# A change to a kernel

A Trainium2 kernel in raw Bass. Each change is traced through the code before it is run; then its result is given, and at the end why.

## The inputs

The reference program's inputs, by name, type and shape:

~~~text
x: float32 [128, 64, 128]
adj: int32 [128, 64, 64]
L0_gnn_W: float32 [128, 128]
L0_gnn_a: float32 [256, 1]
L0_ffn_Wg: float32 [8, 128]
L0_ffn_bg: float32 [8]
L0_ffn_W1: float32 [8, 512, 128]
L0_ffn_b1: float32 [8, 512]
L0_ffn_W2: float32 [8, 128, 512]
L0_ffn_b2: float32 [8, 128]
L1_gnn_weight: float32 [3, 128, 128]
L1_gnn_w_ih: float32 [384, 128]
L1_gnn_w_hh: float32 [384, 128]
L1_gnn_b_ih: float32 [384]
L1_gnn_b_hh: float32 [384]
L1_ffn_gate_w: float32 [128, 16]
L1_ffn_gate_b: float32 [16]
L1_ffn_w1: float32 [16, 128, 256]
L1_ffn_w2: float32 [16, 128, 256]
L1_ffn_w3: float32 [16, 256, 128]
~~~

## The kernel

This version passes the check below. Parts that the changes do not touch are left out, as marked.

~~~python
import concourse.bass as bass
from concourse import mybir
from contextlib import ExitStack
F32 = mybir.dt.float32
BF16 = mybir.dt.bfloat16
I32 = mybir.dt.int32
U32 = mybir.dt.uint32
ALU = mybir.AluOpType
ACT = mybir.ActivationFunctionType
AX = mybir.AxisListType
P = 128
GRAPHS, N, D = 128, 64, 128
TOKENS = GRAPHS * N
NT = TOKENS // P
# ... lines 15 to 24 stand in the diff
E1, H1 = 16, 256
TOPK = 2
LAYERS = 3
REGION = TOKENS + P
ROW = D + 1
class Steps:
    def __init__(self, sem, names):
        self.sem, self.names = sem, names.split()
    def upto(self, name, s):
        return s * len(self.names) + (self.names.index(name) + 1)
def wait(eng, steps, name, s):
    if type(s) is int and s < 0:
        return
    eng.wait_ge(steps.sem, steps.upto(name, s))
def alone(eng, c):
    eng.nop(nofuse=True)
def behind(at, n):
    return type(at.s) is not int or at.s >= n
class At:
    def __init__(self, i, j):
        self.i, self.j = i, j
        self.s = 2 * i + j if type(i) is int else (i * 2 + j if j >= 0 else i * 2 - (-j))
        self.b = j % 2
        k = j // 2
        self.half = i + k if type(i) is int or k >= 0 else i - (-k)
    def back(self, n):
        return self.s - n
def prev(at):
# ... lines 53 to 59 stand in the diff
        def sb(name, shape, dt=F32):
            return ctx.enter_context(nc.sbuf_tensor(name, shape, dt))
        c = Shared()
        c.queue0 = nc.dram_tensor("queue0", (E0 * (REGION + P), ROW), F32, kind="Internal").ap()
        c.queue1 = nc.dram_tensor("queue1", (E1 * (REGION + P), ROW), F32, kind="Internal").ap()
        c.result0 = nc.dram_tensor("result0", (TOPK * TOKENS + 2 * E0 * P, D), F32, kind="Internal").ap()
        c.result1 = nc.dram_tensor("result1", (TOPK * TOKENS + 2 * E1 * P, D), F32, kind="Internal").ap()
        c.x = sb("x_res", [P, NT, D])
        c.ident = sb("ident", [P, P])
        c.before = sb("before", [P, P], BF16)
        c.ones = sb("ones", [P, P], BF16)
        c.iota_e = sb("iota_e", [P, E1 + 1])
        c.region = sb("region", [P, E1 + 1])
        c.carry = sb("carry", [P, E1])
        c.ids = sb("ids", [P, TOPK, NT], I32)
# ... lines 75 to 84 stand in the diff
        c.w_hh = sb("w_hh_sb", [D, 3 * D])
        c.w_agg = sb("w_agg", [D, LAYERS, 3 * D])
        c.b_ih = sb("b_ih_sb", [D, 3])
        c.b_hh = sb("b_hh_sb", [D, 3])
        c.gate1_w = sb("gate1_w_sb", [D, E1])
        c.gate1_b = sb("gate1_b_sb", [P, E1])
        c.filled = ctx.enter_context(nc.semaphore("filled"))
        c.half_made = ctx.enter_context(nc.semaphore("half_made"))
        c.constants_made = ctx.enter_context(nc.semaphore("constants_made"))
        with ExitStack() as stage:
            up = stage.enter_context(nc.sbuf_tensor("w1_sb", [D, E0 * H0], F32))
            down = stage.enter_context(nc.sbuf_tensor("w2_sb", [P, E0 * H0], F32))
            up_b = stage.enter_context(nc.sbuf_tensor("b1_sb", [P, E0 * H0 // P], F32))
            down_b = stage.enter_context(nc.sbuf_tensor("b2_sb", [P, E0 * D], F32))
# ... lines 99 to 104 left out
        with ExitStack() as stage:
            up = stage.enter_context(nc.sbuf_tensor("w12_sb", [D, E1 * 2 * H1], F32))
            down = stage.enter_context(nc.sbuf_tensor("w3_sb", [P, E1 * H1], F32))
            gru_and_routing(nc, c, adj, ((up, w12), (down, w3)))
            experts(nc, c, 1, c.queue1, c.result1, E1, H1 // P, up, down, None, None)
        combine_out(nc, c, out)
class Shared:
    pass
def make_constants(pool, c):
    pool.memset(c.half_neg[:], -0.5).then_inc(c.half_made, 1)
# ... lines 115 to 127 stand in the diff
    pool.wait_ge(c.filled, 2)
    pool.affine_select(out=c.ident[:], in_=c.ident[:], compare_op=ALU.not_equal, fill=1.0,
                       base=0, pattern=[[-1, P]], channel_multiplier=1)
    pool.affine_select(out=c.before[:], in_=c.before[:], compare_op=ALU.is_gt, fill=0.0,
                       base=0, pattern=[[1, P]], channel_multiplier=-1).then_inc(c.constants_made, 1)
    pool.memset(c.pad[:, :, 0:D], 0.0)
    pool.iota(c.pad[:, :, D:ROW].bitcast(I32), pattern=[[P, 2 * E1], [1, 1]],
              base=TOPK * TOKENS, channel_multiplier=1)
# ... lines 136 to 153 left out
        last = v.bn_stats(m.stats[:, t, :], c.x[:, at.s * G + t, :])
# ... lines 155 to 159 left out
        last = v.bn_aggr(m.mv[:, t, :], m.stats[:, t, :])
    last.then_inc(V.sem, 1)
def statistics_3(v, c, m, V, Gs, at):
    wait(v, V, "agg", at.s)
    wait(v, Gs, "shift", at.back(1))
    v.tensor_scalar(m.minus_mean[:], m.mv[:, :, 0], -1.0, None, ALU.mult)
    v.tensor_scalar(m.vare[:], m.mv[:, :, 1], EPS, None, ALU.add).then_inc(V.sem, 1)
def rstd_and_shift(pool, c, m, V, Gs, A, at):
    wait(pool, V, "vare", at.s)
    wait(pool, A, "normed", at.back(1))
    pool.tensor_tensor(m.rstd[:], m.vare[:], c.half_neg[:], ALU.pow).then_inc(Gs.sem, 1)
    wait(pool, Gs, "rstd", at.s)
    pool.tensor_tensor(m.shift[:], m.minus_mean[:], m.rstd[:], ALU.mult).then_inc(Gs.sem, 1)
def normalise(act, c, m, Gs, A, dst, at):
    wait(act, Gs, "shift", at.s)
    for t in range(G):
        last = act.activation(dst[:, t, 0:D], c.x[:, at.s * G + t, :], ACT.Identity,
                              bias=m.shift[:, t:t + 1], scale=m.rstd[:, t:t + 1])
# ... lines 178 to 182 left out
def route_scores(v, r, V, Q, at, experts_n, gate_b):
    s = at.s
    wait(v, Q, "scored", s)
    v.tensor_tensor(r.score[:, :, 0:experts_n], r.ps_score[:, 0:G * experts_n].rearrange("p (t e) -> p t e", t=G),
                    gate_b[:, None, :].to_broadcast([P, G, experts_n]), ALU.add).then_inc(V.sem, 1)
# ... lines 188 to 192 left out
        last = v.max(r.top[b][:, t, :], r.score[:, t, 0:experts_n])
# ... lines 194 to 197 left out
        last = v.max_index(r.where[:, t, :], r.top[b][:, t, :], r.score[:, t, 0:experts_n])
    last.then_inc(V.sem, 1)
def route_hot(v, c, r, V, QR, at, experts_n):
# ... lines 201 to 204 left out
    iota = c.iota_e[:, None, 0:experts_n].to_broadcast([P, G, experts_n])
    for k in range(TOPK):
        v.tensor_tensor(r.hot[k][b][:], iota, bc(r.wheref[:, :, k], experts_n), ALU.is_equal).then_inc(V.sem, 1)
    wait(v, V, "hot1", s)
    wait(v, QR, "ranked", at.back(2))
# ... lines 210 to 213 left out
def route_ranks(v, c, r, V, Q, at, experts_n):
# ... lines 215 to 217 left out
    wait(v, V, "carried", at.back(1))
    v.tensor_tensor(r.rank[:], r.ps_rank[:, 0:G * experts_n].rearrange("p (t e) -> p t e", t=G),
                    carry[:, None, :].to_broadcast([P, G, experts_n]), ALU.add).then_inc(V.sem, 1)
    wait(v, V, "ranked", s)
    v.tensor_tensor(carry, r.ps_rank[:, G * experts_n:(G + 1) * experts_n], carry, ALU.add).then_inc(V.sem, 1)
    for k in range(TOPK):
        v.tensor_tensor(r.pick[k][:], r.hot[k][b][:], r.rank[:], ALU.mult).then_inc(r.picked, 1)
def route_slots(v, r, V, A, at):
    s, b = at.s, at.b
    for k in range(TOPK):
        v.wait_ge(r.picked, s * TOPK + (k + 1))
        v.tensor_reduce(r.slotf[:, k, :], r.pick[k][:], AX.X, ALU.add).then_inc(V.sem, 1)
    wait(v, V, "slot1", s)
    v.tensor_copy(r.slots[b][:], r.slotf[:]).then_inc(V.sem, 1)
    if A:
        wait(v, A, "p1", at.back(1))
    v.tensor_tensor(r.gap[:], r.top[b][:, :, 1], r.top[b][:, :, 0], ALU.subtract).then_inc(V.sem, 1)
def route_vector_3(v, c, r, V, A, at):
    s = at.s
    wait(v, A, "gap_exp", s)
    v.tensor_scalar(r.den[:], r.egap[:], 1.0, None, ALU.add).then_inc(V.sem, 1)
    wait(v, V, "den", s)
    v.reciprocal(c.prob[:, 0, bass.ds(s * G, G)], r.den[:]).then_inc(V.sem, 1)
    wait(v, V, "p0", s)
    v.tensor_tensor(c.prob[:, 1, bass.ds(s * G, G)], r.egap[:], c.prob[:, 0, bass.ds(s * G, G)],
                    ALU.mult).then_inc(V.sem, 1)
def route_tensor(pe, c, r, V, VR, Q, at, experts_n):
    wait(pe, V, "both", at.s)
    wait(pe, VR, "carried", at.back(1))
    for t in range(G + 1):
        cols = r.ps_rank[:, t * experts_n:(t + 1) * experts_n]
# ... lines 249 to 252 left out
def route_buffers(sb, pb, sem, prefix, experts_n):
# ... lines 254 to 259 left out
    r.both = [sb(prefix + f"both{b}", [P, G, experts_n], BF16) for b in range(2)]
# ... lines 261 to 267 left out
    r.rows = [[sb(prefix + f"rows{k}_{b}", [P, G, ROW]) for b in range(2)] for k in range(TOPK)]
# ... lines 269 to 271 left out
def queue_rows(pool, c, r, V, A, queue, at, first=0, last=TOPK * G):
# ... lines 273 to 275 left out
    for k, t in [divmod(m, G) for m in range(first, last)]:
        pool.indirect_dma_start(
            out=queue, out_offset=bass.IndirectOffsetOnAxis(ap=r.slots[at.b][:, k, t:t + 1], axis=0),
            in_=r.rows[k][at.b][:, t, :], in_offset=None).then_inc(r.queued[at.b], 16)
def five_deep(eng, body):
    def step(i, j):
        groups = [At(i, j - lag) for lag in range(5)]
        if type(i) is int:
            groups = [g if 0 <= g.s < NG else None for g in groups]
        body(*groups)
# ... lines 286 to 290 left out
    for n in range(4):
        step(NG // 2, n)
def table_buffers(sb, sem, experts_n):
    b = Shared()
    b.held = sb("t_held", [P, experts_n])
    b.held_i = sb("t_held_i", [P, experts_n], I32)
    b.count_i = sb("t_count_i", [P, experts_n], I32)
    b.count = sb("t_count", [P, experts_n])
# ... lines 299 to 311 stand in the diff
    b.written = sem("t_written")
    b.padded = [sem(f"t_padded{k}") for k in range(2)]
    return b
def tile_table(v, c, b, experts_n):
    count_of = [0]
    def link(instruction):
        count_of[0] += 1
# ... lines 319 to 328 stand in the diff
    link(v.tensor_copy(b.held_i[:], b.held[:]))
    link(v.tensor_scalar(b.count_i[:], b.held_i[:], P.bit_length() - 1, None, ALU.arith_shift_right))
    link(v.tensor_copy(b.count[:], b.count_i[:]))
    link(v.tensor_tensor_scan(b.upto[:, 1:experts_n + 1], b.unit[:], b.count[:], 0.0, ALU.mult, ALU.add))
    link(v.scalar_tensor_tensor(out=b.base[:], in0=b.upto[:], scalar=-float(P),
                                in1=c.region[:, 0:experts_n + 1], op0=ALU.mult, op1=ALU.add))
    link(v.tensor_tensor(b.passed[:], each(b.upto[:, 1:experts_n + 1], experts_n), bc(c.iota_j[:], experts_n),
                         ALU.is_le))
    link(v.tensor_reduce(b.expert[:], b.passed[:], AX.X, ALU.add))
    link(v.tensor_tensor(b.is_it[:], each(c.iota_e[:, 0:experts_n + 1], experts_n + 1),
                         bc(b.expert[:], experts_n + 1), ALU.is_equal))
    link(v.tensor_tensor(b.is_it[:], b.is_it[:], each(b.base[:], experts_n + 1), ALU.mult))
    link(v.tensor_reduce(b.row[:], b.is_it[:], AX.X, ALU.add))
    link(v.scalar_tensor_tensor(out=b.row_i[:], in0=c.iota_j[:], scalar=float(P), in1=b.row[:],
# ... lines 343 to 356 stand in the diff
    eng.dma_start(queue[first:first + per * P, :].rearrange("(u p) r -> p u r", p=P),
                  c.pad[:, experts_n + half * per:experts_n + (half + 1) * per, :]).then_inc(b.padded[half], 16)
    eng.wait_ge(b.carry_made, 1)
    for e in range(half, experts_n, 2):
        at = eng.value_load(c.carry_i[0:1, e:e + 1], min_val=e * REGION, max_val=e * REGION + TOKENS)
        eng.dma_start(queue[bass.ds(at, P), :], c.pad[:, e, :]).then_inc(b.padded[half], 16)
def wait_table(sp, b, experts_n):
    for half in range(2):
        sp.wait_ge(b.padded[half], 16 * (experts_n // 2 + 1))
    sp.wait_ge(b.written, 16 * 2)
def load_share(sp, weights, s, loaded):
    for dst, src in weights:
        share = dst.shape[1] // NG
        sp.dma_start(dst[:, bass.ds(s * share, share)], src[:, bass.ds(s * share, share)]).then_inc(loaded, 16)
def gat_and_routing(nc, c, x, adj, gat_w, gat_wT, gat_a2, gate_w, gate_b, weights, small_weights):
    with ExitStack() as ctx:
        def sb(name, shape, dt=F32):
            return ctx.enter_context(nc.sbuf_tensor("a_" + name, shape, dt))
        def pb(name, shape, dt=F32):
            return ctx.enter_context(nc.psum_tensor("a_" + name, shape, dt))
        def sem(name):
            return ctx.enter_context(nc.semaphore("a_" + name))
# ... lines 379 to 402 left out
        r = route_buffers(sb, pb, sem, "r_", E0)
        table = table_buffers(sb, sem, E0)
        ps_t = pb("ps_t", [P, GN])
        ps_h = pb("ps_h", [P, 2, GN])
# ... lines 407 to 415 left out
        arrived = [sem(f"arrived{b}") for b in range(2)]
# ... lines 417 to 423 left out
        VS = Steps(sem("v_scores"), "ids scores top where wheref hot0 hot1 both")
# ... lines 425 to 433 left out
        def _(sp):
            def load(at, first):
                if not first:
                    sp.wait_ge(arrived[at.b], 32 * at.half)
                    alone(sp, c)
                    wait(sp, VM, "neg", at.back(2))
                    alone(sp, c)
                rows = x[bass.ds(at.s * GN, GN), :]
                sp.dma_start(c.x[:, bass.ds(at.s * G, G), :],
                             rows.rearrange("(t p) d -> p t d", p=P)).then_inc(arrived[at.b], 16)
                sp.dma_start(adj_sb[at.b][:], adj[bass.ds(at.s * GN, GN), :]
                             .rearrange("(t p) d -> p t d", p=P)).then_inc(arrived[at.b], 16)
                if behind(at, 2):
                    load_share(sp, weights, at.back(2), next_loaded)
# ... lines 448 to 466 left out
        def _(pool):
            make_constants(pool, c)
            def body(g0, g1, g2, g3, g4):
                if g4:
                    queue_rows(pool, c, r, VK, AR1, c.queue0, g4, 0, 3)
                if g0:
                    rstd_and_shift(pool, c, norm1, VN1, GN1, AN1, g0)
                if g4:
                    queue_rows(pool, c, r, VK, AR1, c.queue0, g4, 3, 5)
                if g2:
                    rstd_and_shift(pool, c, norm2, VN2, GN2, AN2, g2)
                if g4:
                    queue_rows(pool, c, r, VK, AR1, c.queue0, g4, 5, 8)
            five_deep(pool, body)
        @block.vector
        def _(v):
# ... lines 483 to 489 left out
            def body(g0, g1, g2, g3, g4):
# ... lines 491 to 568 left out
        def _(act):
# ... lines 570 to 572 left out
            def body(g0, g1, g2, g3, g4):
# ... lines 574 to 585 left out
                if g1:
                    wait(act, VA, "centred", g1.s)
                    for q in range(2):
                        rows = slice(q * N, (q + 1) * N)
# ... lines 590 to 617 left out
        def _(pe):
# ... lines 619 to 622 left out
            def body(g0, g1, g2, g3, g4):
# ... lines 624 to 679 left out
def gru_and_routing(nc, c, adj, weights):
    pairs, layers = NG // 2, LAYERS
    with ExitStack() as ctx:
        def sb(name, shape, dt=F32):
            return ctx.enter_context(nc.sbuf_tensor("g_" + name, shape, dt))
        def pb(name, shape, dt=F32):
            return ctx.enter_context(nc.psum_tensor("g_" + name, shape, dt))
        def sem(name):
            return ctx.enter_context(nc.semaphore("g_" + name))
# ... lines 689 to 704 left out
        table = table_buffers(sb, sem, E1)
# ... lines 706 to 715 left out
        arrived = [sem(f"arrived{b}") for b in two]
# ... lines 717 to 727 left out
        QT1, QT2, QT3, QT4 = (Steps(sem(f"q_tail{k}"), n) for k, n in enumerate(("back", "turned", "scored", "ranked")))
# ... lines 729 to 742 left out
        def after(eng, s, u, back=0):
# ... lines 744 to 746 left out
        def after_step(eng, steps, name, u, back=0):
# ... lines 748 to 753 left out
        def _(sp):
            def load(at):
                if type(at.s) is not int or at.s >= 2:
                    sp.wait_ge(arrived[at.b], 32 * at.half)
                    alone(sp, c)
                    wait(sp, VH, "x2", at.back(2))
                    alone(sp, c)
                    wait(sp, VE, "edges", at.back(2))
                    alone(sp, c)
                sp.dma_start(y[at.b][:], results_of(c.result0, at.s)).then_inc(arrived[at.b], 16)
                sp.dma_start(adj_sb[at.b][:], adj[bass.ds(at.s * GN, GN), :]
                             .rearrange("(t p) d -> p t d", p=P)).then_inc(arrived[at.b], 16)
                if behind(at, 2):
                    load_share(sp, weights, at.back(2), next_loaded)
# ... lines 768 to 780 left out
        def _(pool):
            def body(n, has_head, has_run, has_tail):
                late = group(n - 2, 1) if has_tail and (type(n) is not int or n >= 2) else None
                if late:
                    queue_rows(pool, c, r, VK, AT1, c.queue1, late, 0, 4)
                if has_tail:
                    rstd_and_shift(pool, c, tail_norm, VT, GT, AT0, group(n - 1, 0))
                if late:
                    queue_rows(pool, c, r, VK, AT1, c.queue1, late, 4)
                if has_tail:
                    rstd_and_shift(pool, c, tail_norm, VT, GT, AT0, group(n - 1, 1))
                if has_head:
                    rstd_and_shift(pool, c, head_norm, VN, GH, AN, group(n + 1, 0))
                if has_head:
                    rstd_and_shift(pool, c, head_norm, VN, GH, AN, group(n + 1, 1))
                if has_tail:
                    queue_rows(pool, c, r, VK, AT1, c.queue1, group(n - 1, 0))
                if has_tail and not has_run:
                    queue_rows(pool, c, r, VK, AT1, c.queue1, group(n - 1, 1))
            run_steps(pool, body)
        @block.tensor
        def _(pe):
# ... lines 803 to 855 left out
            def body(n, has_head, has_run, has_tail):
# ... lines 857 to 904 left out
        def _(act):
# ... lines 906 to 944 left out
            def body(n, has_head, has_run, has_tail):
                pa = [group(n - 1, b) for b in two] if has_tail else None
                nx = [group(n + 1, b) for b in two] if has_head else None
                order = [(l, b) for l in range(layers) for b in two]
                for k, (l, b) in enumerate(order):
                    if has_run:
                        tok_out(n, l, b)
                    before = (n, *order[k - 1]) if k else (n - 1, *order[-1])
                    if has_run if k else has_tail:
                        gate_z(*before)
                    if k == 5 and has_head and has_run:
                        head(nx[0])
                    if has_run:
                        agg_out(n, l, b)
                    if k == 0 and has_run:
                        head(group(n, 1))
                    if has_run if k else has_tail:
                        new_out(*before)
                    if k == 1 and has_tail and (type(n) is not int or n >= 2):
                        tail_probs(group(n - 2, 1))
                    if k in (2, 3) and has_tail:
                        tail_rows(pa[k - 2])
                    if k in (1, 2) and has_tail:
                        norm_tail(pa[k - 1])
                    if k in (4, 5) and has_head:
                        norm_head(nx[k - 4])
                    if k == 5 and has_tail and not has_head:
                        tail_probs(pa[0])
                    if has_run:
                        gate_r(n, l, b)
                    if k == 5 and has_tail and has_head:
                        tail_probs(pa[0])
                if not has_run and not has_head:
                    tail_probs(pa[1])
                if not has_run and has_head:
                    head(nx[0])
# ... lines 981 to 984 left out
        def _(v):
# ... lines 986 to 989 left out
            def gates_1(n, l, b):
                u = u_of(n, l, b)
                after(v, s_r, u)
                v.scalar_tensor_tensor(out=cand[b][:], in0=ps_hn[b][:], scalar=c.b_hh[:, 2:3], in1=rg[b][:],
                                       op0=ALU.add, op1=ALU.mult).then_inc(VR.sem, 1)
                after_step(v, VR, "reset", u)
                v.tensor_tensor(cand[b][:], ps_n[b][:], cand[b][:], ALU.add).then_inc(VR.sem, 1)
            def gates_2(n, l, b):
# ... lines 998 to 1001 left out
                v.tensor_tensor(rg[b][:], rg[b][:], zg[b][:], ALU.mult).then_inc(VR.sem, 1)
                after_step(v, VR, "scaled", u)
                if l == layers - 1:
                    if type(n) is not int or n >= 1:
                        wait(v, QT1, "back", group(n - 1, b).s)
                v.tensor_tensor(state[l + 1][b][:], rg[b][:], new[b][:], ALU.add).then_inc(VR.sem, 1)
            def add_result(at, k):
                v.wait_ge(arrived[at.b], 32 * at.half + 32)
# ... lines 1010 to 1017 left out
            def make_edges(at):
                v.wait_ge(arrived[at.b], 32 * at.half + 32)
                for q in two:
                    rows = slice(q * N, (q + 1) * N)
# ... lines 1022 to 1024 left out
            def tail_1(at):
                wait(v, QT1, "back", at.s)
                xs = c.x[:, bass.ds(at.s * G, G), :]
                v.tensor_tensor(xs, ps_m[:].rearrange("p (t d) -> p t d", t=G), xs, ALU.add).then_inc(VT.sem, 1)
# ... lines 1029 to 1038 left out
            def body(n, has_head, has_run, has_tail):
                pa = [group(n - 1, b) for b in two] if has_tail else None
                nx = [group(n + 1, b) for b in two] if has_head else None
                for k, (l, b) in enumerate([(l, b) for l in range(layers) for b in two]):
                    if k in (0, 1) and has_tail:
                        tail_1(pa[k])
                    if k == 5 and has_tail and not has_head:
                        route_vector_2(v, c, r, VK, AT2, QT4, pa[1], E1)
                    if has_run:
                        gates_1(n, l, b)
                    if k in (0, 1) and has_tail:
                        tail_2(pa[k])
                        tail_ids(pa[k])
                    if k == 3 and has_tail and not has_run:
                        route_vector_2(v, c, r, VK, AT2, QT4, pa[0], E1)
                    if k in (2, 3) and has_tail:
                        route_vector(v, c, r, VS, QT3, pa[k - 2], E1, c.gate1_b[:], QT4)
                    if k == 4 and has_tail and has_run:
                        route_vector_2(v, c, r, VK, AT2, QT4, pa[0], E1)
                    if k in (4, 5) and has_head:
                        make_edges(nx[k - 4])
                    if k == 5 and has_tail and has_head:
                        route_vector_2(v, c, r, VK, AT2, QT4, pa[1], E1)
                    if has_run:
                        gates_2(n, l, b)
                    if k in (0, 1) and has_head:
                        add_result(nx[0], k)
                    if k == 2 and has_head:
                        head_stats(nx[0])
                        add_result(nx[1], 0)
                    if k == 3 and has_head:
                        add_result(nx[1], 1)
# ... lines 1071 to 1087 stand in the diff
        def pb(name, shape, dt=F32):
# ... lines 1089 to 1256 stand in the diff
                                  scalar=c.prob[:, k, bass.ds(tile, 1)], in1=c.x[:, tile, :],
                                  op0=ALU.mult, op1=ALU.add)
def results_of(result, s):
    return result[bass.ds(s * (TOPK * GN), TOPK * GN), :].rearrange("(t p k) d -> p t k d", p=P, k=TOPK)
def combine_out(nc, c, out):
    buffers = 4
    with ExitStack() as ctx:
        def sem(name):
            return ctx.enter_context(nc.semaphore("o_" + name))
        y = [ctx.enter_context(nc.sbuf_tensor(f"o_y{b}", [P, G, TOPK, D], F32)) for b in range(buffers)]
        arrived = [sem(f"arrived{b}") for b in range(buffers)]
# ... lines 1268 to 1270 left out
        def _(sp):
            def load(s, b):
                sp.dma_start(y[b][:], results_of(c.result1, s)).then_inc(arrived[b], 16)
            def store(s):
                sp.wait_ge(added, s + 1)
                alone(sp, c)
                sp.dma_start(out[bass.ds(s * GN, GN), :].rearrange("(t p) d -> p t d", p=P),
                             c.x[:, bass.ds(s * G, G), :]).then_inc(stored, 16)
# ... lines 1279 to 1288 left out
        def _(act):
            with act.Fori(0, NG // buffers) as i:
                for b in range(buffers):
                    act.wait_ge(arrived[b], (i + 1) * 16)
                    for t in range(G):
                        last = act.activation(y[b][:, t, 1, :], y[b][:, t, 1, :], ACT.Copy,
                                              scale=c.prob[:, 1, bass.ds((i * buffers + b) * G + t, 1)])
                    last.then_inc(scaled, 1)
        @block.vector
        def _(v):
            with v.Fori(0, NG // buffers) as i:
                for b in range(buffers):
                    s = i * buffers + b
                    v.wait_ge(arrived[b], (i + 1) * 16)
# ... lines 1303 to 1308 left out
                    v.tensor_tensor(xs, y[b][:, :, 1, :], xs, ALU.add).then_inc(added, 1)
# ... lines 1310 to 1348 left out
~~~

## The check

Each version is built for the chip and then run in the instruction-level simulator with its race detector on. The run must end, and the outputs must be finite and agree with the reference within bounds. A version can fail by a data race, a semaphore race, a deadlock, NaN or inf, wrong values, a read of memory that it has not written, or a refusal by the build. The simulator fills memory that was never written with NaN and refuses most reads of bytes that still belong to an earlier tile.

## Change 1, to the kernel above

~~~diff
--- before.py
+++ after.py
@@ -15,10 +15,10 @@
 G = 4
 NG = NT // G
 GN = G * P
+PAIR = 2
 UNROLL = 8
 PACK, BITS = 4, 4
-SPAN = PACK + UNROLL
-WORDS = 4
+LEAD = 2
 NEG = -9.0e15
 EPS = 1e-5
 E0, H0 = 8, 512
@@ -53,7 +53,9 @@
     return At(at.i, at.j - 1)
 def tiles_of(experts):
     most = (TOKENS * TOPK - experts) // P + experts
-    return -(-most // UNROLL) * UNROLL
+    return -(-most // 8) * 8
+def words_of(experts):
+    return tiles_of(experts) // PACK
 def program(nc, x, adj, gat_w, gat_wT, gat_a2, gate0_w, gate0_b, w1, b1, w2, b2,
             gnn_wT, w_ihT, w_hhT, b_ih, b_hh, gate1_w, gate1_b, w12, w3, out):
     with ExitStack() as ctx:
@@ -75,10 +77,10 @@
         c.prob = sb("prob", [P, TOPK, NT])
         c.half_neg = sb("half_neg", [P, G])
         c.pad = sb("pad", [P, 2 * E1, ROW])
-        c.iota_j = sb("iota_j", [P, SPAN])
-        c.digit = sb("digit", [P, SPAN])
+        c.iota_j = sb("iota_j", [P, PACK])
+        c.digit = sb("digit", [P, PACK])
         c.tile_row = sb("tile_row", [1, tiles_of(E1)], I32)
-        c.tile_experts = sb("tile_experts", [1, tiles_of(E1) // UNROLL + 1, WORDS], I32)
+        c.tile_words = sb("tile_words", [1, LEAD + words_of(E1) + PACK], I32)
         c.carry_i = sb("carry_i", [1, E1], I32)
         c.gnn_w = sb("gnn_w", [D, LAYERS * D])
         c.w_ih = sb("w_ih_sb", [D, 3 * D])
@@ -115,13 +117,14 @@
     pool.memset(c.ident[:], 0.0).then_inc(c.filled, 1)
     pool.memset(c.before[:], 1.0).then_inc(c.filled, 1)
     pool.memset(c.ones[:], 1.0)
-    for q in range(SPAN):
-        pool.memset(c.digit[:, q:q + 1], float(1 << (BITS * (q % PACK))))
+    for q in range(PACK):
+        pool.memset(c.digit[:, q:q + 1], float(1 << (BITS * q)))
+    pool.memset(c.tile_words[:], 0)
     pool.iota(c.iota_e[:], pattern=[[1, E1 + 1]], base=0, channel_multiplier=0,
               allow_small_or_imprecise_dtypes=True)
     pool.iota(c.region[:], pattern=[[REGION, E1 + 1]], base=0, channel_multiplier=0,
               allow_small_or_imprecise_dtypes=True)
-    pool.iota(c.iota_j[:], pattern=[[1, SPAN]], base=-PACK, channel_multiplier=UNROLL,
+    pool.iota(c.iota_j[:], pattern=[[1, PACK]], base=0, channel_multiplier=PACK,
               allow_small_or_imprecise_dtypes=True)
     for k in range(TOPK):
         pool.iota(c.ids[:, k, :], pattern=[[TOPK * P, NT]], base=k, channel_multiplier=TOPK)
@@ -299,13 +302,13 @@
     b.unit = sb("t_unit", [P, experts_n])
     b.upto = sb("t_upto", [P, experts_n + 1])
     b.base = sb("t_base", [P, experts_n + 1])
-    b.passed = sb("t_passed", [P, SPAN, experts_n])
-    b.is_it = sb("t_is_it", [P, SPAN, experts_n + 1])
-    b.expert = sb("t_expert", [P, SPAN])
-    b.row = sb("t_row", [P, SPAN])
-    b.row_i = sb("t_row_i", [P, SPAN], I32)
-    b.word = sb("t_word", [P, SPAN // PACK])
-    b.word_i = sb("t_word_i", [P, WORDS], I32)
+    b.passed = sb("t_passed", [P, PACK, experts_n])
+    b.is_it = sb("t_is_it", [P, PACK, experts_n + 1])
+    b.expert = sb("t_expert", [P, PACK])
+    b.row = sb("t_row", [P, PACK])
+    b.row_i = sb("t_row_i", [P, PACK], I32)
+    b.word = sb("t_word", [P, 1])
+    b.word_i = sb("t_word_i", [P, 1], I32)
     b.carry_made = sem("t_carry_made")
     b.made = sem("t_made")
     b.step = sem("t_step")
@@ -319,10 +322,9 @@
         instruction.then_inc(b.step, 1)
         v.wait_ge(b.step, count_of[0])
     def each(ap, n):
-        return ap[:, None, :].to_broadcast([P, SPAN, n])
+        return ap[:, None, :].to_broadcast([P, PACK, n])
     v.tensor_copy(c.carry_i[0:1, 0:experts_n], c.carry[0:1, 0:experts_n]).then_inc(b.carry_made, 1)
     v.memset(b.unit[:], 1.0)
-    v.memset(b.word_i[:], 0)
     v.memset(b.upto[:, 0:1], 0.0)
     link(v.scalar_tensor_tensor(out=b.held[:], in0=c.carry[:, 0:experts_n], scalar=float(P - 1),
                                 in1=c.region[:, 0:experts_n], op0=ALU.add, op1=ALU.subtract))
@@ -343,14 +345,15 @@
                                 op0=ALU.mult, op1=ALU.add))
     link(v.tensor_scalar(b.expert[:], b.expert[:], float(experts_n - 1), None, ALU.min))
     link(v.tensor_tensor(b.expert[:], b.expert[:], c.digit[:], ALU.mult))
-    link(v.tensor_reduce(b.word[:], b.expert[:].rearrange("p (w q) -> p w q", q=PACK), AX.X, ALU.add))
-    v.tensor_copy(b.word_i[:, 0:SPAN // PACK], b.word[:]).then_inc(b.made, 1)
+    link(v.tensor_reduce(b.word[:], b.expert[:], AX.X, ALU.add))
+    v.tensor_copy(b.word_i[:], b.word[:]).then_inc(b.made, 1)
 def write_table(eng, c, b, experts_n):
-    rounds = tiles_of(experts_n) // UNROLL
+    words = words_of(experts_n)
     eng.wait_ge(b.made, 1)
-    eng.dma_start(c.tile_row[0:1, 0:rounds * UNROLL].rearrange("o (i k) -> o i k", k=UNROLL),
-                  b.row_i[0:rounds, PACK:SPAN]).then_inc(b.written, 16)
-    eng.dma_start(c.tile_experts[0:1, 0:rounds + 1, :], b.word_i[0:rounds + 1, :]).then_inc(b.written, 16)
+    eng.dma_start(c.tile_row[0:1, 0:words * PACK].rearrange("o (w q) -> o w q", q=PACK),
+                  b.row_i[0:words, :]).then_inc(b.written, 16)
+    eng.dma_start(c.tile_words[0:1, LEAD:LEAD + words].rearrange("o (w q) -> o w q", q=1),
+                  b.word_i[0:words, :]).then_inc(b.written, 16)
 def pad_queues(eng, c, b, queue, experts_n, half):
     per = experts_n // 2
     first = experts_n * REGION + half * per * P
@@ -1071,17 +1074,18 @@
                         head_stats(nx[1])
             run_steps(v, body)
             tile_table(v, c, table, E1)
-class Tile:
+class Pair:
     def __init__(self, i, k):
         self.i, self.k = i + k // UNROLL if k >= 0 or type(i) is int else i - (-(k // UNROLL)), k % UNROLL
-        self.j = self.i * UNROLL + self.k
+        self.s = self.i * UNROLL + self.k
     def done(self, back=0):
-        return self.j + (1 - back) if back <= 1 else self.j - (back - 1)
+        return self.s + (1 - back) if back <= 1 else self.s - (back - 1)
     def first(self, n):
-        return type(self.i) is int and self.j < n
+        return type(self.i) is int and self.s < n
 def experts(nc, c, layer, queue, result, experts_n, chunks, up, down, up_b, down_b):
-    tiles = tiles_of(experts_n)
-    wide = 512
+    pairs = tiles_of(experts_n) // PAIR
+    wide, held_pairs = 512, 4
+    up_lag, down_lag = 2, 4
     with ExitStack() as ctx:
         def sb(name, shape, dt=F32):
             return ctx.enter_context(nc.sbuf_tensor(f"e{layer}_" + name, shape, dt))
@@ -1089,168 +1093,193 @@
             return ctx.enter_context(nc.psum_tensor(f"e{layer}_" + name, shape, dt))
         def sem(name):
             return ctx.enter_context(nc.semaphore(f"e{layer}_" + name))
-        xq = [sb(f"xq{k}", [P, ROW]) for k in range(UNROLL)]
-        xT = [sb(f"xT{b}", [P, P]) for b in range(2)]
-        up_of = [sb(f"up_of{b}", [P, wide]) for b in range(2)]
-        th = sb("th", [P, H1])
-        gated = [sb(f"gated{b}", [P, H1]) for b in range(2)]
-        hT = [sb(f"hT{b}", [P, chunks * P]) for b in range(4)]
-        ids = [sb(f"ids{k}", [P, 1]) for k in range(UNROLL)]
-        y = [sb(f"y{k}", [P, D]) for k in range(UNROLL)]
+        xq = [sb(f"xq{k}", [P, PAIR, ROW]) for k in range(held_pairs)]
+        xT = [sb(f"xT{b}", [P, PAIR, P]) for b in range(4)]
+        up_of = [sb(f"up_of{b}", [P, PAIR, wide]) for b in range(4)]
+        gate = [sb(f"gate{b}", [P, PAIR, H1]) for b in range(4)] if layer else None
+        hT = [sb(f"hT{b}", [P, PAIR, chunks * P]) for b in range(4)]
+        ids = [sb(f"ids{k}", [P, PAIR, 1]) for k in range(UNROLL)]
+        y = [sb(f"y{k}", [P, PAIR, D]) for k in range(UNROLL)]
         ps_x = [pb(f"ps_x{b}", [P, 512]) for b in range(2)]
-        ps_h = [pb(f"ps_h{b}", [P, wide]) for b in range(2)]
+        ps_h = [pb(f"ps_h{b}", [P, PAIR, wide]) for b in range(2)]
         ps_y = [pb(f"ps_y{b}", [P, 512]) for b in range(2)]
-        arrived = [sem(f"arrived{k}") for k in range(UNROLL)]
-        x_turned, xT_copied, h_made, hT_ready = sem("x_turned"), sem("xT_copied"), sem("h_made"), sem("hT_ready")
-        up_copied, ids_copied = sem("up_copied"), sem("ids_copied")
-        h_tanh, h_gated, y_made, y_copied = sem("h_tanh"), sem("h_gated"), sem("y_made"), sem("y_copied")
+        arrived = [sem(f"arrived{k}") for k in range(held_pairs)]
+        x_turned, xT_copied, ids_copied, up_copied = sem("x_turned"), sem("xT_copied"), sem("ids_copied"), sem("up_copied")
+        h_made, gate_made, hT_act, hT_vec = sem("h_made"), sem("gate_made"), sem("hT_act"), sem("hT_vec")
+        y_made, y_copied = sem("y_made"), sem("y_copied")
         sent = [sem(f"sent{k}") for k in range(UNROLL)]
-        def steps(eng, body, weights_used=False):
+        def steps(eng, body, first_word=0, words=0):
             held = []
             def step(i, k):
-                lagged = [Tile(i, k - lag) for lag in (0, 1, 3)]
-                if weights_used:
-                    for lag, t in zip((0, 1, 3), lagged):
-                        t.held, t.word = held, (k - lag) // PACK + 1
+                now, at_up, at_down = (Pair(i, k - lag) for lag in (0, up_lag, down_lag))
+                if words and k == 0:
+                    at = i * (UNROLL * PAIR // PACK) + first_word
+                    held[:] = nc.values_load_multi_w_load_instructions(
+                        c.tile_words[0:1, bass.ds(at, words)], engines=[eng.engine], min_val=0,
+                        max_val=(1 << (BITS * PACK)) - 1,
+                        skip_runtime_bounds_check_because="expert_of masks what it takes from a word")[1]
+                def expert_of(lag, t):
+                    tile = (k - lag) * PAIR + t
+                    return (held[tile // PACK + LEAD - first_word] >> (BITS * (tile % PACK))) & (experts_n - 1)
                 if type(i) is int:
-                    lagged = [t if 0 <= t.j < tiles else None for t in lagged]
-                body(*lagged, lambda: load_words(i, k))
-            def load_words(i, k):
-                if weights_used and k == 0:
-                    row = c.tile_experts[0:1, bass.ds(i, 1), :].rearrange("p i w -> p (i w)")
-                    held[:] = [nc.values_load_multi_w_load_instructions(
-                        row, engines=[eng.engine], min_val=0, max_val=(1 << (BITS * PACK)) - 1,
-                        skip_runtime_bounds_check_because="expert_of masks what it takes from a word")[1]]
+                    now, at_up, at_down = (p if 0 <= p.s < pairs else None for p in (now, at_up, at_down))
+                body(now, at_up, at_down, expert_of)
             for k in range(UNROLL):
                 step(0, k)
-            with eng.Fori(1, tiles // UNROLL) as i:
+            with eng.Fori(1, pairs // UNROLL) as i:
                 for k in range(UNROLL):
                     step(i, k)
-            for k in range(3):
-                step(tiles // UNROLL, k)
+            for k in range(pairs % UNROLL + down_lag):
+                step(pairs // UNROLL, k)
         block = ctx.enter_context(nc.Block())
         @block.sync
         def _(sp):
-            def load(t):
-                at = sp.value_load(c.tile_row[0:1, bass.ds(t.j, 1)], min_val=0,
-                                   max_val=experts_n * (REGION + P) - P)
-                if not t.first(UNROLL):
-                    sp.wait_ge(ids_copied, t.done(UNROLL))
+            def load(p, rows):
+                if not p.first(held_pairs):
+                    sp.wait_ge(ids_copied, p.done(held_pairs))
                     alone(sp, c)
-                    sp.wait_ge(x_turned, t.done(UNROLL))
-                    alone(sp, c)
-                sp.dma_start(xq[t.k][:], queue[bass.ds(at, P), :]).then_inc(arrived[t.k], 16)
-            for k in range(UNROLL):
-                load(Tile(0, k))
-            with sp.Fori(1, tiles // UNROLL) as i:
-                for k in range(UNROLL):
-                    load(Tile(i, k))
+                for t in range(PAIR):
+                    sp.dma_start(xq[p.k % held_pairs][:, t, :], queue[bass.ds(rows[t], P), :]
+                                 ).then_inc(arrived[p.k % held_pairs], 16)
+            def some(i, first, last):
+                for k in range(first, last, 2):
+                    at = i * (UNROLL * PAIR) + k * PAIR
+                    rows = nc.values_load_multi_w_load_instructions(
+                        c.tile_row[0:1, bass.ds(at, 2 * PAIR)], engines=[sp.engine], min_val=0,
+                        max_val=experts_n * (REGION + P) - P,
+                        skip_runtime_bounds_check_because="the table holds rows of the queue only")[1]
+                    load(Pair(i, k), rows[0:PAIR])
+                    load(Pair(i, k + 1), rows[PAIR:2 * PAIR])
+            some(0, 0, UNROLL)
+            with sp.Fori(1, pairs // UNROLL) as i:
+                some(i, 0, UNROLL)
+            some(pairs // UNROLL, 0, pairs % UNROLL)
         @block.gpsimd
         def _(pool):
-            def send(t0, t1, t3, words):
-                if t3 is None:
-                    return
-                pool.wait_ge(y_copied, t3.done())
-                alone(pool, c)
-                pool.indirect_dma_start(
-                    out=result, out_offset=bass.IndirectOffsetOnAxis(ap=ids[t3.k][:].bitcast(U32), axis=0),
-                    in_=y[t3.k][:], in_offset=None).then_inc(sent[t3.k], 16)
-            steps(pool, send)
+            def body(now, at_up, at_down, expert_of):
+                if at_down:
+                    pool.wait_ge(y_copied, at_down.done())
+                    alone(pool, c)
+                    for t in range(PAIR):
+                        pool.indirect_dma_start(
+                            out=result, out_offset=bass.IndirectOffsetOnAxis(ap=ids[at_down.k][:, t, :].bitcast(U32), axis=0),
+                            in_=y[at_down.k][:, t, :], in_offset=None).then_inc(sent[at_down.k], 16)
+            steps(pool, body)
             for k in range(UNROLL):
-                pool.wait_ge(sent[k], 16 * tiles // UNROLL)
-        def expert_of(t):
-            return (t.held[0][t.word] >> (BITS * (t.k % PACK))) & (experts_n - 1)
+                pool.wait_ge(sent[k], 16 * PAIR * (pairs // UNROLL + (k < pairs % UNROLL)))
         @block.tensor
         def _(pe):
-            def body(t0, t1, t3, words):
-                if t0:
-                    pe.wait_ge(arrived[t0.k], 16 * (t0.i + 1))
-                    if not t0.first(2):
-                        pe.wait_ge(xT_copied, t0.done(2))
-                    pe.transpose(ps_x[t0.k % 2][:, 0:P], xq[t0.k][:, 0:D], c.ident[:]).then_inc(x_turned, 1)
-                if t1:
-                    pe.wait_ge(xT_copied, t1.done())
-                    pe.wait_ge(up_copied, t1.done())
-                    if not t1.first(2):
-                        pe.wait_ge(hT_ready, t1.done(2))
-                    for q in range(wide // P):
-                        last = pe.matmul(ps_h[t1.k % 2][:, q * P:(q + 1) * P],
-                                         up_of[t1.k % 2][:, q * P:(q + 1) * P], xT[t1.k % 2][:],
-                                         start=True, stop=True)
+            def body(now, at_up, at_down, expert_of):
+                if now:
+                    b = now.k % 2
+                    pe.wait_ge(arrived[now.k % held_pairs], now.i * (16 * PAIR * 2) + 16 * PAIR * (now.k // held_pairs + 1))
+                    if not now.first(2):
+                        pe.wait_ge(xT_copied, now.done(2))
+                    for t in range(PAIR):
+                        last = pe.transpose(ps_x[b][:, t * P:(t + 1) * P], xq[now.k % held_pairs][:, t, 0:D], c.ident[:])
+                    last.then_inc(x_turned, 1)
+                if at_up:
+                    b = at_up.k % 2
+                    pe.wait_ge(xT_copied, at_up.done())
+                    pe.wait_ge(up_copied, at_up.done())
+                    if not at_up.first(2):
+                        if layer == 0:
+                            pe.wait_ge(hT_act, at_up.done(2))
+                        pe.wait_ge(hT_vec, at_up.done(2))
+                    for t in range(PAIR):
+                        for q in range(wide // P):
+                            last = pe.matmul(ps_h[b][:, t, q * P:(q + 1) * P],
+                                             up_of[at_up.k % 4][:, t, q * P:(q + 1) * P], xT[at_up.k % 4][:, t, :],
+                                             start=True, stop=True)
                     last.then_inc(h_made, 1)
-                words()
-                if t3:
-                    e3 = expert_of(t3)
-                    pe.wait_ge(hT_ready, t3.done())
-                    if not t3.first(2):
-                        pe.wait_ge(y_copied, t3.done(2))
-                    for q in range(chunks):
-                        last = pe.matmul(ps_y[t3.k % 2][:, 0:D], hT[t3.k % 4][:, q * P:(q + 1) * P],
-                                         down[:, bass.ds(e3 * (chunks * P) + q * P, P)],
-                                         start=(q == 0), stop=(q == chunks - 1))
+                if at_down:
+                    b = at_down.k % 2
+                    if not at_up:
+                        if layer == 0:
+                            pe.wait_ge(hT_act, at_down.done())
+                        pe.wait_ge(hT_vec, at_down.done())
+                    if not at_down.first(2):
+                        pe.wait_ge(y_copied, at_down.done(2))
+                    for t in range(PAIR):
+                        e = expert_of(down_lag, t)
+                        for q in range(chunks):
+                            last = pe.matmul(ps_y[b][:, t * D:(t + 1) * D], hT[at_down.k % 4][:, t, q * P:(q + 1) * P],
+                                             down[:, bass.ds(e * (chunks * P) + q * P, P)],
+                                             start=(q == 0), stop=(q == chunks - 1))
                     last.then_inc(y_made, 1)
-            steps(pe, body, True)
+            steps(pe, body, 0, 4)
         @block.scalar
         def _(act):
-            def body(t0, t1, t3, words):
-                if t0:
-                    act.wait_ge(x_turned, t0.done())
-                    if not t0.first(2):
-                        act.wait_ge(h_made, t0.done(2))
-                    act.activation(xT[t0.k % 2][:], ps_x[t0.k % 2][:, 0:P], ACT.Copy).then_inc(xT_copied, 1)
-                words()
-                if t0 and layer == 1:
-                    act.activation(up_of[t0.k % 2][:], up[:, bass.ds(expert_of(t0) * wide, wide)],
-                                   ACT.Copy).then_inc(up_copied, 1)
-                if t1 and layer == 0:
-                    e1 = expert_of(t1)
-                    act.wait_ge(h_made, t1.done())
-                    if not t1.first(4):
-                        act.wait_ge(y_made, t1.done(4))
+            def turned_out(now):
+                act.wait_ge(x_turned, now.done())
+                act.activation(xT[now.k % 4][:].rearrange("p t d -> p (t d)"), ps_x[now.k % 2][:, 0:PAIR * P],
+                               ACT.Copy).then_inc(xT_copied, 1)
+            def relu_body(now, at_up, at_down, expert_of):
+                if now:
+                    turned_out(now)
+                if at_up:
+                    act.wait_ge(h_made, at_up.done())
+                    if not at_up.first(4):
+                        act.wait_ge(y_made, at_up.done(4))
+                    e = expert_of(up_lag, 0)
                     for q in range(chunks):
                         cols = slice(q * P, (q + 1) * P)
-                        last = act.activation(hT[t1.k % 4][:, cols], ps_h[t1.k % 2][:, cols], ACT.Relu,
-                                              bias=up_b[:, bass.ds(e1 * chunks + q, 1)])
-                    last.then_inc(hT_ready, 1)
-                if t1 and layer == 1:
-                    act.wait_ge(h_made, t1.done())
-                    if not t1.first(1):
-                        act.wait_ge(h_gated, t1.done(1))
-                    act.activation(th[:], ps_h[t1.k % 2][:, 0:H1], ACT.Tanh, scale=0.5).then_inc(h_tanh, 1)
-            steps(act, body, True)
+                        last = act.activation(hT[at_up.k % 4][:, 0, cols], ps_h[at_up.k % 2][:, 0, cols], ACT.Relu,
+                                              bias=up_b[:, bass.ds(e * chunks + q, 1)])
+                    last.then_inc(hT_act, 1)
+            def silu_body(now, at_up, at_down, expert_of):
+                if now:
+                    turned_out(now)
+                if at_up:
+                    act.wait_ge(h_made, at_up.done())
+                    act.activation(gate[at_up.k % 4][:], ps_h[at_up.k % 2][:, :, 0:H1], ACT.Silu).then_inc(gate_made, 1)
+                if at_down:
+                    act.wait_ge(y_made, at_down.done())
+                    act.activation(y[at_down.k][:].rearrange("p t d -> p (t d)"), ps_y[at_down.k % 2][:, 0:PAIR * D],
+                                   ACT.Copy).then_inc(y_copied, 1)
+            if layer == 0:
+                steps(act, relu_body, 1, 4)
+            else:
+                steps(act, silu_body)
         @block.vector
         def _(v):
-            def body(t0, t1, t3, words):
-                if t0:
-                    v.wait_ge(arrived[t0.k], 16 * (t0.i + 1))
-                    if not t0.first(UNROLL):
-                        v.wait_ge(sent[t0.k], t0.i * 16)
-                    v.tensor_copy(ids[t0.k][:], xq[t0.k][:, D:ROW]).then_inc(ids_copied, 1)
-                words()
-                if t0 and layer == 0:
-                    if not t0.first(2):
-                        v.wait_ge(h_made, t0.done(2))
-                    v.tensor_copy(up_of[t0.k % 2][:], up[:, bass.ds(expert_of(t0) * wide, wide)]
-                                  ).then_inc(up_copied, 1)
-                if t1 and layer == 1:
-                    v.wait_ge(h_tanh, t1.done())
-                    v.scalar_tensor_tensor(out=gated[t1.k % 2][:], in0=th[:], scalar=1.0, in1=ps_h[t1.k % 2][:, 0:H1],
-                                           op0=ALU.add, op1=ALU.mult).then_inc(h_gated, 1)
-                    v.wait_ge(h_gated, t1.done())
-                    if not t1.first(4):
-                        v.wait_ge(y_made, t1.done(4))
-                    v.scalar_tensor_tensor(out=hT[t1.k % 4][:], in0=gated[t1.k % 2][:], scalar=0.5,
-                                           in1=ps_h[t1.k % 2][:, H1:2 * H1], op0=ALU.mult,
-                                           op1=ALU.mult).then_inc(hT_ready, 1)
-                if t3:
-                    v.wait_ge(y_made, t3.done())
-                    if layer == 0:
-                        e3 = expert_of(t3)
-                        v.tensor_tensor(y[t3.k][:], ps_y[t3.k % 2][:, 0:D], down_b[:, bass.ds(e3 * D, D)],
-                                        ALU.add).then_inc(y_copied, 1)
-                    else:
-                        v.tensor_copy(y[t3.k][:], ps_y[t3.k % 2][:, 0:D]).then_inc(y_copied, 1)
-            steps(v, body, layer == 0)
+            def begin(now, expert_of):
+                v.wait_ge(x_turned, now.done())
+                if not now.first(UNROLL):
+                    v.wait_ge(sent[now.k], now.i * (16 * PAIR))
+                v.tensor_copy(ids[now.k][:], xq[now.k % held_pairs][:, :, D:ROW]).then_inc(ids_copied, 1)
+                for t in range(PAIR):
+                    last = v.tensor_copy(up_of[now.k % 4][:, t, :], up[:, bass.ds(expert_of(0, t) * wide, wide)])
+                last.then_inc(up_copied, 1)
+            def relu_body(now, at_up, at_down, expert_of):
+                if now:
+                    begin(now, expert_of)
+                if at_up:
+                    v.wait_ge(h_made, at_up.done())
+                    e = expert_of(up_lag, 1)
+                    for q in range(chunks):
+                        cols = slice(q * P, (q + 1) * P)
+                        last = v.tensor_scalar(hT[at_up.k % 4][:, 1, cols], ps_h[at_up.k % 2][:, 1, cols],
+                                               up_b[:, bass.ds(e * chunks + q, 1)], 0.0, ALU.add, ALU.max)
+                    last.then_inc(hT_vec, 1)
+                if at_down:
+                    v.wait_ge(y_made, at_down.done())
+                    for t in range(PAIR):
+                        e = expert_of(down_lag, t)
+                        last = v.tensor_tensor(y[at_down.k][:, t, :], ps_y[at_down.k % 2][:, t * D:(t + 1) * D],
+                                               down_b[:, bass.ds(e * D, D)], ALU.add)
+                    last.then_inc(y_copied, 1)
+            def gated_body(now, at_up, at_down, expert_of):
+                if now:
+                    begin(now, expert_of)
+                if at_up:
+                    v.wait_ge(gate_made, at_up.done())
+                    v.tensor_tensor(hT[at_up.k % 4][:], ps_h[at_up.k % 2][:, :, H1:2 * H1], gate[at_up.k % 4][:],
+                                    ALU.mult).then_inc(hT_vec, 1)
+            if layer == 0:
+                steps(v, relu_body, 0, 6)
+            else:
+                steps(v, gated_body, 2, 4)
 def combine(v, c, y, t, k, g):
     tile = g * G + t
     return v.scalar_tensor_tensor(out=c.x[:, tile, :], in0=y[:, t, k, :],
~~~

### Trace

1. Hunks in order.
- Constants: `PAIR = 2` and `LEAD = 2` come in; `SPAN` and `WORDS` go.
- `tiles_of` rounds to 8; `words_of` is new.
- `iota_j` and `digit` shrink to `PACK` columns; `tile_words` [1, LEAD+words+PACK] replaces `tile_experts`.
- `make_constants`: `digit` memsets, a memset of `tile_words`, `iota_j` = 4p+q.
- Table buffers shrink to `PACK`; `word_i` is [P,1] and loses its memset.
- `write_table`: two DMAs into `tile_row` and `tile_words`, both on `b.written`.
- `Tile` becomes `Pair`.
- `experts`: buffers per pair, `ps_h` two banks each, new semaphores `gate_made`, `hT_act`, `hT_vec`, lags 2 and 4, all five engine bodies rewritten.

2. Counts. `E0` = 8: (16384−8)//128 = 127, +8 = 135, rounded 136; 68 pairs, 34 words, 68//8 = 8, 68%8 = 4. `E1` = 16: 127+16 = 143, rounded 144; 72 pairs, 36 words, 9 rounds, remainder 0. `tile_words` has 2+36+4 = 42 entries. PSUM: `ps_x` 2 banks, `ps_h` 2×2, `ps_y` 2, total 8 of 8.

3. Table. Partition p, column q is tile 4p+q, so `row_i[0:words, :]` flattens into `tile_row` in tile order, and `word_i[w]` lands at `tile_words[LEAD+w]`. `word_i` is written whole by `v.tensor_copy(b.word_i[:], b.word[:])`, so the removed memset is not needed. `b.written` still gets two increments, matching `16 * 2` in `wait_table`. The largest word is 65535, exact in fp32. The Pool memset of `tile_words` precedes the `affine_select` carrying `constants_made`; the lines where other engines wait on it are left out.

4. Word windows. Each round loads at `at = 4i + first_word`. Tile offset (k−lag)·2+t sits in global word 4i + tile//4, table entry 4i+tile//4+2, so `held` index tile//4 + LEAD − first_word is right.
- PE (0,4), lag 4: offsets −8..7, tile//4 −2..1, index 0..3.
- ACT (1,4), lag 2, t=0: offsets −4..10, tile//4 −1..2, index 0..3.
- DVE layer 0 (0,6): lag 0 gives index 2..5, lag 2 gives 1..4, lag 4 gives 0..3.
- DVE layer 1 (2,4): index 0..3.
Furthest read: DVE layer 1 at i=9 reads entries 38..41, inside 42. Entries 0, 1 and the tail hold the memset's zeros. SP's last load for layer 0 is i=8, k=2: entries 132..135 of `tile_row`, all written.

5. `arrived`. Pair s uses slot k%4 with two DMAs, 32 per use. PE waits `now.i*64 + 32*(k//4+1)`: pair 0 needs 32, pair 4 needs 64, pair 8 needs 96, pair 67 (i=8,k=3) needs 544 = 17 uses. Can a later use fill the count? SP issues pair s+4 after `ids_copied` ≥ s+1, which follows `v.wait_ge(x_turned, now.done())`, which follows PE's full wait for pair s. That chain also replaces the removed SP wait on `x_turned` and the removed DVE wait on `arrived`.

6. PE buffers. `ps_x[b]` reuse waits `xT_copied` ≥ s−1, pair s−2 copied. `xT[s%4]` was last read by up(s−4), issued at step s−2; the removed `h_made` wait is covered because ACT itself waited `h_made` ≥ s−3 at step s−2, and DVE did the same in layer 0 for `up_of`. In layer 1 DVE waited `gate_made` ≥ s−3, which ACT raises after `h_made`. In a steady step at_down.s = at_up.s−2, so `at_up.done(2)` equals `at_down.done()`; that wait on `hT_act`/`hT_vec` both frees `ps_h[b]` and readies `hT`. For the last two steps `if not at_up:` supplies it.

7. PSUM banks. Layer 0: ACT reads `ps_h[..][:, 0, cols]`, DVE `[:, 1, cols]`; each t is 512 fp32, its own bank. Layer 1: ACT reads both banks, DVE follows on `gate_made`. ACT's Silu of pair u+2 follows `h_made`, which follows `hT_vec` ≥ u+1. In `ps_y` the t=0 group ends before t=1 starts; the Trainium skill, "PSUM — Partial Sum Buffer", says a first matmul clears bits, not data, so the finished sum stays. `y_copied` ≥ d−1 frees the bank.

8. `hT[u%4]` rewritten by DVE with no `y_made` wait: is down(u−4) finished? It is issued at step u; up(u) at step u+2, and the same page states matmuls start and complete in program order, so `h_made` ≥ u+1 covers it. In layer 0 DVE also waited `y_made` ≥ u−3 at step u. `gate[u%4]`: ACT's `h_made` ≥ u+1 follows PE's `hT_vec` ≥ u−1, past DVE's read of pair u−4.

9. `y[d.k]` rewritten against the scatter of pair d−8. Layer 0: DVE writes it at step d+4 and waited `sent[k]` ≥ 32i in `begin` at step d. Layer 1: the writer is now ACT, which never waits on `sent`. Chain: DVE waits `sent[k]` ≥ 32·i, then raises `up_copied` to d+1; PE waits for it before up(d) at step d+2, later issues down(d) raising `y_made`; ACT waits `y_made` ≥ d+1. For d = 8: `sent[0]` ≥ 32, both scatters of pair 0. The next increments on `sent[0]` need `y_copied` ≥ 9, so the count is unambiguous. The write is ordered through three engines.

10. `ids[d.k]` read by Pool after `y_copied` ≥ d+1. `ids_copied` precedes `up_copied` on DVE's queue; in layer 0 `y_copied` is a later DVE instruction, in layer 1 it descends from `up_copied`. The PSUM page gives the VectorE queue as strict FIFO, and the original kernel's `ids` copy reached Pool only through a later DVE increment, so the detector's acceptance of such a chain is shown by a passing run; here the chain holds four steps of DVE work.

11. Deadlock? DVE at step s waits for the scatter of s−8, made at step s−4 from `y_copied` of step s−4. Within a step: PE turn(s) needs ACT step s−2; up(s−2) needs `hT` of s−4, written at step s−2; down(s−4) needs `y_copied` of s−6 from step s−2. ACT and DVE wait only on PE work of the same step. Every edge points backwards. Final waits: layer 0, k<4 gives 32·9, else 32·8; layer 1 gives 32·9. The tail runs 8 steps (layer 0, pairs 64..67 down at k=4..7) and 4 steps (layer 1).

12. Values and operands. Old: 0.5·a·(1+tanh(a/2))·b = silu(a)·b; new: `ACT.Silu` of columns 0:H1 times H1:2·H1, one PSUM input on DVE. `Silu` is listed in the Trainium skill, "ScalarE: Activation LUTs". The DVE Relu is add of a per-partition bias then max with 0.0, t=1's expert. DVE in layer 0 holds six words and SP four rows in registers; the Trainium skill does not say how many registers a sequencer has.

13. Space, layer 1, bytes per partition: `xq` 4128, `xT` 4096, `up_of` 16384, `gate` 8192, `hT` 8192, `y` 8192, about 49 KiB; weights 32768+16384; shared about 32768 + `pad` 16512 + roughly 14 KiB. Near 160 KiB, well under 208.

14. No fault follows from the printed lines. The riskiest access is ACT's write of `y[at_down.k]` in layer 1, closed by `v.wait_ge(sent[now.k], now.i * (16 * PAIR))` through `up_copied` and `y_made`. Remaining risk, in order: a build refusal over registers or the element-wide `tile_words` DMA, then a race report on a long chain. The forecast is a pass.

Verdict before the run: it passes the check (chance of passing: 62 in 100).

### Result

The version passed the check. It also gave the right result on a Trainium2 chip.

## Why change 1 passed

A near version failed with a data race:

~~~text
PsumBankConflict: PSUM bank conflict (core 0): Activation READ(e0_ps_h0) and the earlier DVE READ(e0_ps_h0) both use PSUM bank 2, partitions 0-31, and nothing orders them: the earlier instruction is DVE instruction #961 and engine Activation is only synchronized with DVE instructions through #954.
[cut]
~~~

From that version to this one:

~~~diff
--- before.py
+++ after.py
@@ -1087,5 +1087,4 @@
     wide, held_pairs = 512, 4
     up_lag, down_lag = 2, 4
-    on_act = chunks - 1
     with ExitStack() as ctx:
         def sb(name, shape, dt=F32):
@@ -1223,10 +1222,9 @@
                     if not at_up.first(4):
                         act.wait_ge(y_made, at_up.done(4))
-                    for t in range(PAIR):
-                        e = expert_of(up_lag, t)
-                        for q in range(on_act):
-                            cols = slice(q * P, (q + 1) * P)
-                            last = act.activation(hT[at_up.k % 4][:, t, cols], ps_h[at_up.k % 2][:, t, cols], ACT.Relu,
-                                                  bias=up_b[:, bass.ds(e * chunks + q, 1)])
+                    e = expert_of(up_lag, 0)
+                    for q in range(chunks):
+                        cols = slice(q * P, (q + 1) * P)
+                        last = act.activation(hT[at_up.k % 4][:, 0, cols], ps_h[at_up.k % 2][:, 0, cols], ACT.Relu,
+                                              bias=up_b[:, bass.ds(e * chunks + q, 1)])
                     last.then_inc(hT_act, 1)
             def silu_body(now, at_up, at_down, expert_of):
@@ -1259,10 +1257,9 @@
                 if at_up:
                     v.wait_ge(h_made, at_up.done())
-                    for t in range(PAIR):
-                        e = expert_of(up_lag, t)
-                        for q in range(on_act, chunks):
-                            cols = slice(q * P, (q + 1) * P)
-                            last = v.tensor_scalar(hT[at_up.k % 4][:, t, cols], ps_h[at_up.k % 2][:, t, cols],
-                                                   up_b[:, bass.ds(e * chunks + q, 1)], 0.0, ALU.add, ALU.max)
+                    e = expert_of(up_lag, 1)
+                    for q in range(chunks):
+                        cols = slice(q * P, (q + 1) * P)
+                        last = v.tensor_scalar(hT[at_up.k % 4][:, 1, cols], ps_h[at_up.k % 2][:, 1, cols],
+                                               up_b[:, bass.ds(e * chunks + q, 1)], 0.0, ALU.add, ALU.max)
                     last.then_inc(hT_vec, 1)
                 if at_down:
~~~

The exposed place is layer 0's Relu, which the change splits between ScalarE and VectorE. After `h_made`, neither `relu_body` waits for the other engine's read of `ps_h[at_up.k % 2]`, so the two reads may run concurrently; ScalarE's further wait on `y_made` concerns an older pair. The deciding rule is in the Trainium skill, "PSUM — Partial Sum Buffer": two engines on one bank and quadrant collide, read against read included, even on disjoint columns. The message applies the same rule.

`ps_h` is `[P, PAIR, wide]` with `wide` = 512 fp32, so each t is exactly one 2 KiB bank. ScalarE reads only `ps_h[at_up.k % 2][:, 0, cols]`, VectorE only `[:, 1, cols]`: different banks, no wait needed.

The near version split by column: with `on_act = chunks - 1`, ScalarE took `range(on_act)` and VectorE `range(on_act, chunks)`, each for both t, so both engines read both banks unordered. The message names that: Activation READ and DVE READ of `e0_ps_h0`, bank 2, with Activation synchronized only through #954 against DVE's #961. The original kernel was safe because ScalarE alone read `ps_h` in layer 0. In layer 1 both engines read both banks, ordered by `v.wait_ge(gate_made, at_up.done())` and, for the next use, by `hT_vec` then `h_made`.

The near version's effect on a chip is not run; that page reports error status 1004 and wrong reads.

The trace in hindsight. Step 7 decided it: "each t is 512 fp32, its own bank". Step 13 is loose in two terms: the listed buffers come to 49184 bytes, which is 48 KiB and not "about 49 KiB", and the printed shared tiles beyond `x_res` and `pad` come to 12472 bytes, about 12 KiB and not 14. The sum 49184 + 49152 + 32768 + 16512 + 12472 is about 156 KiB, so "Near 160 KiB" and the conclusion stand. Step 11 is false in "ACT and DVE wait only on PE work of the same step": in layer 1 DVE also waits on ACT's `gate_made` of the same step, in layer 0 ACT waits on `y_made` of an earlier step, and DVE waits on `sent`. None of these closes a cycle, since the Silu that raises `gate_made` needs no DVE work of the same step, so the finding of no deadlock stands. Step 3 rested on left-out waits for `constants_made`; step 10 leaned on the earlier passing run. The result settles the doubts over registers, the element-wide `tile_words` DMA, `ACT.Silu` and the long chains, for this simulator run and this chip result.

To carry over. When the evacuation of one PSUM tensor is divided between ScalarE and VectorE with no wait between them, map each engine's slices to 2 KiB banks: a split by whole bank is safe, while a split by columns inside one bank on the same partitions collides, even for two reads.
